# A change to a kernel

A Trainium2 kernel in raw Bass. Each change is traced through the code before it is run; then its result is given, and at the end why.

## The inputs

From the reference program:

~~~python
kernel_name = 'mk_cond_resid_d2_seqx_r8_5d1e61'
~~~

The reference program's inputs, by name, type and shape:

~~~text
x: float32 [32, 32, 512]
itok_Bx16_0_63: int32 [32, 16]
itok_B_207_1644: int32 [32]
itok_B_0_7: int32 [32]
L0_cond_Wq: float32 [4096, 512]
L0_cond_Wk: float32 [1024, 512]
L0_cond_Wv: float32 [1024, 512]
L0_cond_Wo: float32 [512, 4096]
L0_cond_q_norm_w: float32 [128]
L0_cond_k_norm_w: float32 [128]
L0_cond_k_cache: float32 [64, 32, 8, 128]
L0_cond_v_cache: float32 [64, 32, 8, 128]
L1_cond_W: float32 [512, 512]
L1_cond_Wr: float32 [8, 512]
L1_cond_A: float32 [8, 16, 512]
L1_cond_B: float32 [8, 512, 16]
~~~

## The kernel

This version passes the check below. Parts that the changes do not touch are left out, as marked.

~~~python
from contextlib import ExitStack
import concourse.bass as bass
from concourse import mybir
ALU = mybir.AluOpType
ACT = mybir.ActivationFunctionType
AX = mybir.AxisListType
F32 = mybir.dt.float32
F32R = mybir.dt.float32r
I32 = mybir.dt.int32
BF16 = mybir.dt.bfloat16
P = 128
BATCH, SEQ, HID = 32, 32, 512
D, HQ, HK = 128, 32, 8
PAGES, PSIZE, NPP = 64, 32, 16
L = NPP * PSIZE
REP = HQ // HK
GK = 2
GROUPS = HK // GK
TILES = BATCH * SEQ // P
ROWS = P // SEQ
PAIRS = ROWS * GK
KC = HID // P
LC = L // P
PPC = P // PSIZE
KEYS = L + SEQ
SLOTS = 4
HALVES = 10
PARTS = GROUPS * HALVES + 4
NBLK = 3
# ... lines 30 to 33 left out
BIG = 1e30
E_, R_ = 8, 16
ER = E_ * R_
# ... lines 37 to 49 left out
def program(nc, xT, x, kv, wqkv, wo, block_table, seqlens, lang, qw, kw, inv_freq, w1T, aT, bT, out, y_dram):
    UNITS = 8
    UNIT_PAGES = PAGES // UNITS
    UNIT_TILES = range(1, 1 + UNITS // 2)
# ... lines 54 to 62 left out
    with ctx:
        sb = lambda n, s, d=F32: ctx.enter_context(nc.sbuf_tensor(n, s, d))
        pb = lambda n, s: ctx.enter_context(nc.psum_tensor(n, s, F32))
# ... lines 66 to 78 left out
        sumsq = sb("sumsq", [P, NBLK, REP])
        meansq = sb("meansq", [P, NBLK, REP])
        rstd = sb("rstd", [P, REP])
# ... lines 82 to 84 left out
        v_own = sb("v_own", [P, ROWS, GK * D])
        qT_hi = sb("qT_hi", [P, GK, ROWS, REP, SEQ], F32R)
        qT_lo = sb("qT_lo", [P, GK, ROWS, REP, SEQ], F32R)
        v_rows = sb("v_rows", [P, ROWS, LC, GK * D])
# ... lines 89 to 97 stand in the diff
        pT = sb("pT", [P, L + P])
        oT_hi = sb("oT_hi", [P, GQ, P], F32R)
        oT_lo = sb("oT_lo", [P, GQ, P], F32R)
        mask = sb("mask", [P, ROWS, KEYS], BF16)
        y_tile = sb("y_tile", [P, HID])
        ident = sb("ident", [P, P])
# ... lines 104 to 108 left out
        minus_half = sb("minus_half", [P, REP])
        eps = sb("eps", [P, REP])
# ... lines 111 to 120 left out
        SX = pb("SX", [P, 1024])
        PT = pb("PT", [P, 1024])
        O = pb("O", [P, 512])
        KT = pb("KT", [P, 512])
        PROJ = pb("PROJ", [P, 512])
        MISC = pb("MISC", [P, 512])
        names = ("pos_in row_in row_ready consts_in lang_in bt_in ident_ready iota_ready setup trig const_ready idx_ready v_zero "
                 "stage0_in stage1_in w1_in w_hi_ready w_lo_ready xT_in x_hi_ready x_ready y_init y_in y_added y_stored "
                 "proj_done raw_ready sq_ready ms_ready pow_ready uv_ready sum_ready rot_ready table_ready "
                 "kT_new_done kT_new_hi_ready kT_new_ready slots_ready q_turned qT_hi_ready qT_ready v_own_ready "
                 "ku_done ku_hi ku_ready ku_stored list_ready list_stored pages_in pages_read mask_made mask_stored mask0_in mask1_in "
                 "s_done min_ready exp_done rden_ready probs_ready "
                 "pT_done pT_ready pv_done o_hi_ready o_ready y_done "
                 "l1_turned l1_thi l1_tlo l1_h l1_hcopy l1_g l1_e l1_gh l1_ghT l1_ghThi l1_ghTlo "
                 "l1_base l1_sum l1_out trig_w step_idx_ready base_ready warm").split()
        sm = {n: sem(n) for n in names}
        kv_in = [sem(f"kv{b}_in") for b in range(ROWS)]
        kp_in = [sem(f"kp{b}_in") for b in range(ROWS)]
        kn_in = [sem(f"kn{k}_in") for k in range(2)]
        kn0_in = [sem(f"kn0_in{c}") for c in range(4)]
        l1_y_in = [sem(f"l1_y{b}_in") for b in range(ROWS)]
# ... lines 142 to 154 stand in the diff
        lower = raw[:, 64:128].rearrange("p (e f) -> p e f", e=E_)
        rank = raw[:, 128:192].rearrange("p (t e) -> p t e", t=TILES)
        gate = raw[:, 192:256].rearrange("p (t e) -> p t e", t=TILES)
# ... lines 158 to 168 left out
        wide = [SX[:, 0:512], SX[:, 512:1024], PT[:, 0:512], PT[:, 512:1024], O[:, :], KT[:, :]]
        narrow = [PROJ, MISC]
        y_turned = lambda t: lambda c: (wo_hi[:, t, c * P:(c + 1) * P], wo_lo[:, t, c * P:(c + 1) * P])
        SX_AT = 512 - 9 * SEQ
        score_parts = ((0, 9), (9, NPP + 1))
# ... lines 174 to 179 stand in the diff
            return src, [dst[:, :, z, :, :].rearrange("p q h s -> p h q s") for z in range(2)]
        def unit_split(u, startup):
# ... lines 182 to 198 stand in the diff
            group(GROUPS - 1, True)
        def fetch_page(eng, b, j, reg):
            at = eng.snap(reg, min_val=0, max_val=(GROUPS * PAGES - 1) * PAGE_BYTES)
            eng.dma_start(kT[:, b, j, :, :, :].rearrange("p z h s -> p (z h s)").bitcast(U8),
# ... lines 203 to 207 left out
        WO_FIRST = 2 * NBLK
# ... lines 209 to 237 left out
        def table_parts(t):
            c, s = ((a[:, t, :] if isinstance(t, int) else a[:, bass.ds(t, 1), :].rearrange("p a n -> p (a n)"))
                    for a in (cos, sin))
            for z in range(2):
                for f in range(2):
                    cols = slice(f * 64, (f + 1) * 64)
# ... lines 244 to 248 left out
        def _(sp):
            for s in credits:
                sp.sem_inc(s, CREDIT)
# ... lines 252 to 255 left out
            def load_half(g, m):
                src = (wqkv[bass.ds(g * NBLK + m // 2, 1), :, :] if m < WO_FIRST
# ... lines 258 to 261 left out
            def next_half(g, m):
                sp.wait_ge(sm["w_lo_ready"], g * HALVES + m - 1)
                sp.nop(nofuse=True)
                load_half(g, m)
            def load_l1(m):
                sp.wait_ge(sm["w_lo_ready"], GROUPS * HALVES + m - 1)
                if m < 2:
                    dst, src = stage[:, m, :, :], w1T.rearrange("p (c n) -> p c n", c=KC)[:, 2 * m:2 * m + 2, :]
                else:
                    dst, src = l1_stage(m), aT.rearrange("p (c n) -> p c n", c=KC) if m == 2 else bT[:, :]
                sp.dma_start(dst, src).then_inc(sm["stage1_in" if m % 2 else "stage0_in"], 16)
            def load_x(i, tn):
                sp.wait_ge(sm["x_ready"], i)
                sp.nop(nofuse=True)
                sp.dma_start(x_raw[:, :, :], xT[bass.ds(tn, 1), :, :].rearrange("a p n -> p (a n)")
                             .rearrange("p (c n) -> p c n", c=KC)).then_inc(sm["xT_in"], 16)
            def load_list(i):
                sp.dma_start(pages[:, :], page_dram[bass.ds(i, 1), :]).then_inc(sm["pages_in"], 16)
            def read_pages(i, half):
                sp.wait_ge(sm["pages_in"], (i + 1) * 16)
                sp.nop(nofuse=True)
                sp.reg_load(page, pages[0:1, half * 2 * NPP:(half + 1) * 2 * NPP]
                            .rearrange("a (b j) -> a b j", b=2)[:, :, 0:SP_PAGES])
            def load_pages(i, b):
                sp.wait_ge(sm["s_done"], (i - 1) * PAIRS + b * GK + GK)
                sp.nop(nofuse=True)
# ... lines 288 to 296 stand in the diff
                             .rearrange("(c p) n -> p c n", p=P)).then_inc(kn_in[k], 16)
            def store_unit(n, g, u, startup):
                sp.wait_ge(sm["ku_ready"], n + 1)
                sp.nop(nofuse=True)
                src = unit_split(u, startup)
                sp.dma_start(kT_dram[bass.ds(g * PAGES + u * UNIT_PAGES, UNIT_PAGES), :, :].rearrange("q d n -> d q n"),
                             src.rearrange("p q z h s -> p q (z h s)").bitcast(F32)).then_inc(sm["ku_stored"], 16)
            def load_mask(i, t, half):
                sp.wait_ge(sm["min_ready"], CREDIT + (i - 1) * PAIRS + half * PAIRS // 2 + PAIRS // 2)
                sp.nop(nofuse=True)
                rows = mask_dram[bass.ds(t * ROWS + 2 * half, 2), :].rearrange("(a b) n -> a (b n)", a=1)
                sp.dma_start(mask[:, 2 * half:2 * half + 2, :].rearrange("p b n -> p (b n)"),
                             rows.to_broadcast([P, 2 * KEYS])).then_inc(sm["mask1_in" if half else "mask0_in"], 16)
            sp.dma_start(pages_i, block_table.to_broadcast([P, BATCH * NPP])).then_inc(sm["bt_in"], 16)
            for c in range(4):
                sp.dma_start(v_rows[:, c, :, :], kv[c * 4 * P:(c + 1) * 4 * P, 0:GK * D].rearrange("(c p) n -> p c n", p=P)
                             ).then_inc(kn0_in[c], 16)
            sp.dma_start(x_raw[:, :, :], xT[0, :, :].rearrange("p (c n) -> p c n", c=KC)).then_inc(sm["xT_in"], 16)
            load_half(0, 0)
            load_half(0, 1)
# ... lines 317 to 328 stand in the diff
                sp.wait_ge(sm["w_lo_ready"], half + 1)
                load_half(0, 4 + half)
            sp.wait_ge(sm["mask_stored"], 16)
            for half in range(2):
                sp.dma_start(mask[:, 2 * half:2 * half + 2, :].rearrange("p b n -> p (b n)"),
                             mask_dram[2 * half:2 * half + 2, :].rearrange("(a b) n -> a (b n)", a=1)
                             .to_broadcast([P, 2 * KEYS])).then_inc(sm["mask1_in" if half else "mask0_in"], 16)
            sp.wait_ge(sm["ku_stored"], 16 * UNITS)
# ... lines 337 to 342 stand in the diff
                    sp.wait_ge(sm["x_ready"], 1)
                    sp.dma_start(x_raw[:, :, :], xT[1, :, :].rearrange("p (c n) -> p c n", c=KC)).then_inc(sm["xT_in"], 16)
# ... lines 345 to 352 stand in the diff
                i = g * TILES + t
                fixed = isinstance(t, int)
                last = final and fixed and t == TILES - 1
# ... lines 356 to 362 stand in the diff
                sp.wait_ge(sm["y_stored"], (i + 1) * 16)
# ... lines 364 to 372 stand in the diff
                if not last:
                    read_pages(i + 1, 0)
                    load_pages(i + 1, 0)
                if fixed and t == 0:
# ... lines 377 to 379 left out
                if not last:
                    load_mask(i + 1, tn, 0)
                if fixed and t == 0:
                    next_half(g, WO_FIRST + 3)
                if not last:
# ... lines 385 to 390 stand in the diff
                    read_pages(i + 1, 1)
                    load_pages(i + 1, 2)
                if ending:
                    next_half(g + 1, WO_FIRST + 1)
                if not final and fixed and t == TILES - 2:
# ... lines 396 to 398 left out
                if not last:
                    load_pages(i + 1, 3)
                    if not (final and fixed and t == TILES - 2):
                        sp.wait_ge(sm["pages_read"], i + 2)
                        sp.nop(nofuse=True)
                        load_list(i + 2)
                    load_mask(i + 1, tn, 1)
                if not final and fixed and t == TILES - 2:
# ... lines 407 to 409 left out
                if fixed and t == TILES - 3:
# ... lines 411 to 413 left out
                    else:
                        sp.wait_ge(sm["ku_stored"], (g + 2) * 16 * UNITS)
                        sp.nop(nofuse=True)
                        next_half(g + 1, 0)
# ... lines 418 to 423 stand in the diff
                    for b in range(ROWS):
                        if b < ROWS - 1:
                            sp.wait_ge(sm["pv_done"], CREDIT + i * PAIRS + b * GK + GK)
# ... lines 427 to 434 left out
                sp.wait_ge(sm["y_added"], CREDIT + i + 1)
                sp.nop(nofuse=True)
# ... lines 437 to 445 left out
        def _(pe):
            xs = lambda c: (x_hi[:, c, :], x_lo[:, c, :])
            def proj(i, k, part, wcount):
# ... lines 449 to 453 left out
                if first % 2 == 0:
                    pe.wait_ge(sm["w_lo_ready"], wcount + 2 * k + (first + n - 1) // 2 + 1)
# ... lines 456 to 469 left out
            def turn_q(i, h):
                pe.wait_ge(sm["rot_ready"], i * NBLK + 2 + h)
                if h == 0:
                    pe.wait_ge(sm["kT_new_ready"], i + 1)
                else:
                    pe.wait_ge(sm["raw_ready"], i * NBLK + NBLK)
                dst = PROJ if h else MISC
                for r in range(REP):
                    tr = nc.tensor.transpose(dst[:, r * P:(r + 1) * P], q_rot[:, h, r * D:(r + 1) * D], ident[:, :])
                tr.then_inc(sm["q_turned"], 1)
            def q_of(b, h):
                return tuple(q[:, h, b, :, :].rearrange("p r s -> p (r s)") for q in (qT_hi, qT_lo))
            def score(i, p):
                b, h = p // GK, p % GK
                n = i * PAIRS + p
                if p < GK:
                    pe.wait_ge(sm["qT_ready"], i * GK + p + 1)
                if p % SLOTS == 0:
                    pe.wait_ge(sm["slots_ready"], i * 2 + p // SLOTS + 1)
                if h == 0:
                    pe.wait_ge(kp_in[b], (i + 1) * 16 * NPP)
                pe.wait_ge(sm["min_ready"], CREDIT + n)
                q_hi, q_lo = q_of(b, h)
                for j0, j1 in score_parts:
                    k_hi, k_lo = (kT[:, b, j0:j1, z, h, :] for z in range(2))
                    mm = three_pass(SX[:, SX_AT + j0 * SEQ:SX_AT + j1 * SEQ], lambda c: (q_hi, q_lo), lambda c: (k_hi, k_lo), 1, 0, 0)
                mm.then_inc(sm["s_done"], 1)
            def turn_probs(i, p):
# ... lines 498 to 519 stand in the diff
                if h == 0 and first == 0:
                    pe.wait_ge(sm["y_added"], CREDIT + i)
                pe.wait_ge(sm["w_lo_ready"], wcount + 2 * h)
                pe.wait_ge(sm["o_ready"], CREDIT + i * PAIRS + PAIRS - GK + h + 1)
                mm = three_pass(MISC[:, :], lambda c: (oT_hi[:, c, :], oT_lo[:, c, :]),
                                lambda c: (wo_hi[:, c, :], wo_lo[:, c, :]), n, h * REP + first, GQ - 1)
                if h == GK - 1 and first + n == REP:
# ... lines 527 to 529 left out
            for u in range(UNITS):
                pe.wait_ge(kn0_in[u // 2], 16)
                if u >= 6:
                    pe.wait_ge(sm["ku_ready"], u - 5)
                turn_unit(wide[u % 6], v_rows[:, u // 2, 2 * (u % 2):2 * (u % 2) + 2, :])
            for half in halves:
                proj(0, 0, half, 0)
# ... lines 537 to 549 stand in the diff
                end_of_group = fixed and t == TILES - 1
                last = final and end_of_group
                wcount = g * HALVES + (HALVES if end_of_group else 0)
                fill = [[(0, c) for c in range(KC)], [(1, 0), (1, 1)], [(1, 2), (1, 3)],
                        [(2, 0), (2, 1)], [(2, 2), (2, 3)], [], [], []]
                for p in range(PAIRS):
                    turn_probs(i, p)
                    u = unit_at(t, p)
                    if u is not None and not final:
# ... lines 559 to 570 stand in the diff
                    if not last and p == 3:
                        pe.wait_ge(sm["y_added"], CREDIT + i)
# ... lines 573 to 585 stand in the diff
                for c in range(KC):
                    tr = nc.tensor.transpose(wide[t % 6][:, c * P:(c + 1) * P], y_of(t)[:, c * P:(c + 1) * P], ident[:, :])
                tr.then_inc(sm["l1_turned"], 1)
            def down(t):
# ... lines 590 to 592 left out
                three_pass(narrow[t % 2][:, 0:ER + E_], y_turned(t),
                           lambda c: (w_hi[:, 1, c, 0:ER + E_], w_lo[:, 1, c, 0:ER + E_]), KC, 0, KC - 1
# ... lines 595 to 599 left out
            def turn_gh(t):
# ... lines 601 to 603 left out
                nc.tensor.transpose(narrow[t % 2][:, 0:P], gh[:, t, :], ident[:, :]).then_inc(sm["l1_ghT"], 1)
# ... lines 605 to 611 left out
            pe.wait_ge(sm["w_lo_ready"], PARTS)
            pe.wait_ge(sm["min_ready"], CREDIT + GROUPS * TILES * PAIRS)
            pe.wait_ge(sm["o_ready"], CREDIT + GROUPS * TILES * PAIRS)
            for t in range(TILES):
                if t % 2 == 0:
                    pe.wait_ge(l1_y_in[t // 2], 16)
                if t == TILES - 1:
                    pe.wait_ge(sm["y_added"], CREDIT + GROUPS * TILES)
# ... lines 620 to 622 left out
                if t == 2:
                    pe.wait_ge(sm["y_added"], CREDIT + GROUPS * TILES)
# ... lines 625 to 639 left out
        def _(act):
            act.dma_start(seq_i[:, :], seqlens.to_broadcast([P, BATCH])).then_inc(sm["pos_in"], 16)
            act.dma_start(freq[:, :], inv_freq.to_broadcast([P, D // 2])).then_inc(sm["pos_in"], 16)
            act.dma_start(row_i[:, :], seqlens.rearrange("a b -> b a")).then_inc(sm["row_in"], 16)
            act.dma_start(norm_w[:, 0, :], qw.to_broadcast([P, D])).then_inc(sm["consts_in"], 16)
            act.dma_start(norm_w[:, 1, :], kw.to_broadcast([P, D])).then_inc(sm["consts_in"], 16)
            act.dma_start(lang_i[:, :], lang.to_broadcast([P, BATCH])).then_inc(sm["lang_in"], 16)
            page = [act.alloc_register(f"act_page{j}") for j in range(ROWS * ACT_PAGES)]
            def read_pages(i):
# ... lines 649 to 651 left out
                act.sem_inc(sm["pages_read"], 1)
# ... lines 653 to 655 left out
            def take_unit(n, u, ps, startup):
# ... lines 657 to 661 left out
                nc.scalar.activation(hi, src, ACT.Copy).then_inc(sm["ku_hi"], 1)
# ... lines 663 to 667 left out
            def take_block(i, k):
                act.wait_ge(sm["sq_ready"], i * NBLK + k)
                act.wait_ge(sm["proj_done"], i * NBLK + k + 1)
                act.wait_ge(sm["uv_ready"], i * NBLK + k)
                if k == 0:
                    nc.scalar.activation(raw[:, 0:GK * D], PROJ[:, 0:GK * D], ACT.Copy)
                    act.wait_ge(sm["v_own_ready"], i)
                    nc.scalar.activation(v_next[:, :], PROJ[:, GK * D:512], ACT.Copy).then_inc(sm["raw_ready"], 1)
                else:
                    nc.scalar.activation(raw[:, :], PROJ[:, :], ACT.Copy).then_inc(sm["raw_ready"], 1)
            def square_block(i, k):
                act.wait_ge(sm["raw_ready"], i * NBLK + k + 1)
                act.wait_ge(sm["ms_ready"], i * NBLK + k)
                n = GK if k == 0 else REP
                for r in range(n):
                    sq = nc.scalar.activation(squares[:, r * D:(r + 1) * D], raw[:, r * D:(r + 1) * D], ACT.Square,
                                              accum_out=sumsq[:, k, r:r + 1])
                sq.then_inc(sm["sq_ready"], 1)
            def keep_v(i):
                act.wait_ge(sm["raw_ready"], i * NBLK + 1)
                act.wait_ge(sm["pv_done"], CREDIT + i * PAIRS)
# ... lines 689 to 693 left out
            def take_kT_new(i):
                act.wait_ge(sm["kT_new_done"], i + 1)
                act.wait_ge(sm["slots_ready"], 2 * i)
                nc.scalar.activation(k_new[:, :, 0, :, :].rearrange("p b h s -> p h b s"),
                                     K_NEW.rearrange("p (h b s) -> p h b s", h=GK, b=ROWS), ACT.Copy
                                     ).then_inc(sm["kT_new_hi_ready"], 1)
            def fill_slots(i, half):
                act.wait_ge(sm["kT_new_ready"], i + 1)
                if not (isinstance(i, int) and i == 0):
                    act.wait_ge(sm["s_done"], (i - 1) * PAIRS + (half + 1) * (PAIRS // 2))
                bs = slice(2 * half, 2 * half + 2)
                nc.scalar.activation(kT[:, bs, NPP, :, :, :].rearrange("p b z h s -> p b (z h s)"),
                                     k_new[:, bs, :, :, :].rearrange("p b z h s -> p b (z h s)"), ACT.Copy
                                     ).then_inc(sm["slots_ready"], 1)
            def take_qT(i, h):
                act.wait_ge(sm["q_turned"], i * GK + h + 1)
                src = PROJ if h else MISC
                nc.scalar.activation(qT_hi[:, h, :, :, :].rearrange("p b r s -> p r b s"),
                                     src[:, :].rearrange("p (r b s) -> p r b s", r=REP, b=ROWS), ACT.Copy
                                     ).then_inc(sm["qT_hi_ready"], 1)
            def take_pT(i, p):
                act.wait_ge(sm["pT_done"], i * PAIRS + p + 1)
# ... lines 716 to 730 stand in the diff
                nc.scalar.activation(hi, src, ACT.Copy).then_inc(sm["w_hi_ready"], 1)
            def round_weights(g, t, p, final):
                for m in range(HALVES):
# ... lines 734 to 737 left out
                    if own:
                        act.wait_ge(sm["y_done"], CREDIT + g * TILES)
                    else:
                        act.wait_ge(sm["proj_done"], (g + 1) * TILES * NBLK - NBLK + m // 2 + 1)
                    round_half(group * HALVES, m, half_parts(m)[0], stage[:, m % 2, :, :])
                for m in range(4):
                    if final and (t, p) == L1_HI_AT[m]:
                        act.wait_ge(sm["proj_done"], GROUPS * TILES * NBLK - NBLK + max(m - 1, 0) + 1)
                        round_half(GROUPS * HALVES, m, l1_parts(m)[0], l1_stage(m))
            act.wait_ge(sm["setup"], 1)
            nc.scalar.activation(warm[:, :], half_pi[:, 0:1], ACT.Sin).then_inc(sm["warm"], 1)
            def startup_block(k, in_count, src):
                for half in range(2):
# ... lines 751 to 753 left out
                    nc.scalar.activation(w_hi[:, k, c:c + 2, :], src(half), ACT.Copy).then_inc(sm["w_hi_ready"], 1)
            for u in range(UNITS):
                take_unit(u, u, wide[u % 6], True)
            act.wait_ge(sm["xT_in"], 16)
            nc.scalar.activation(x_hi[:, :, :], x_raw[:, :, :], ACT.Copy).then_inc(sm["x_hi_ready"], 1)
# ... lines 759 to 763 left out
            nc.scalar.activation(warm[:, :], half_pi[:, 0:1], ACT.Exp).then_inc(sm["warm"], 1)
            take_block(0, 0)
            square_block(0, 0)
            startup_block(2, 48, lambda half: stage[:, half, :, :])
            take_block(0, 1)
# ... lines 769 to 774 stand in the diff
            take_qT(0, 0)
            take_block(0, 2)
            square_block(0, 2)
            for b in range(1, ROWS):
                load_pages(b, 0, ACT_PAGES)
            exponent(0, 0)
            act.dma_start(y_dram[:, :], x[:, :]).then_inc(sm["y_init"], 16)
            take_qT(0, 1)
# ... lines 783 to 788 stand in the diff
                ending = isinstance(t, int) and t == TILES - 1
                def next_pages(p):
                    if p == 0:
                        if ending:
                            act.wait_ge(sm["ku_stored"], (g + 2) * 16 * UNITS)
                            act.nop(nofuse=True)
                        read_pages(i + 1)
                    if p % GK == 0:
                        act.wait_ge(sm["s_done"], i * PAIRS + p + GK)
                        act.nop(nofuse=True)
                    load_pages(p // GK, p % GK * (ACT_PAGES // GK), ACT_PAGES // GK)
                for p in range(PAIRS):
# ... lines 801 to 830 stand in the diff
            def take_h(t):
                act.wait_ge(sm["l1_h"], t + 1)
                nc.scalar.activation(h_all[:, t, :], narrow[t % 2][:, 0:ER + E_], ACT.Copy).then_inc(sm["l1_hcopy"], 1)
            for t in range(TILES):
                act.wait_ge(sm["l1_turned"], t + 1)
                if t == 0:
                    act.wait_ge(sm["y_done"], CREDIT + GROUPS * TILES)
                nc.scalar.activation(wo_hi[:, t, :], wide[t % 6], ACT.Copy).then_inc(sm["l1_thi"], 1)
# ... lines 839 to 843 left out
            nc.scalar.activation(expo, lg, ACT.Exp).then_inc(sm["l1_e"], 1)
            for t in range(TILES):
                act.wait_ge(sm["l1_ghT"], t + 1)
                nc.scalar.activation(x_hi[:, t % 4, :], narrow[t % 2][:, 0:P], ACT.Copy).then_inc(sm["l1_ghThi"], 1)
        @block.vector
        def _(dve):
# ... lines 850 to 855 left out
            def rest_half(n, m, lo, hi, src):
                dve.wait_ge(sm["w_hi_ready"], n + m + 1)
                dve.wait_ge(sm["w_lo_ready"], n + m)
                V.tensor_tensor(lo, src, hi.bitcast(F32), ALU.subtract).then_inc(sm["w_lo_ready"], 1)
# ... lines 860 to 874 left out
            def split_x(i):
                dve.wait_ge(sm["xT_in"], (i + 1) * 16)
                if not (isinstance(i, int) and i == 0):
                    dve.wait_ge(sm["proj_done"], i * NBLK)
                    V.tensor_copy(x_hi[:, :, :], x_raw[:, :, :]).then_inc(sm["x_hi_ready"], 1)
                dve.wait_ge(sm["x_hi_ready"], i + 1)
                V.tensor_tensor(x_lo[:, :, :], x_raw[:, :, :], x_hi[:, :, :].bitcast(F32), ALU.subtract
                                ).then_inc(sm["x_ready"], 1)
            def rotate(i, k):
# ... lines 884 to 887 left out
                n, tc = (GK, 2) if k == 0 else (REP, 0)
                w = n * D
                V.tensor_tensor(rope_u[:, 0:w].rearrange("p (r d) -> p r d", d=D), raw[:, 0:w].rearrange("p (r d) -> p r d", d=D),
                                table[:, tc:tc + 1, :].to_broadcast([P, n, D]), ALU.mult)
                r4 = lambda a: a[:, 0:w].rearrange("p (r f d) -> p r f d", r=n, f=2)
                V.scalar_tensor_tensor(r4(rope_v)[:, :, 0, :], r4(raw)[:, :, 1, :], -1.0,
                                       table[:, tc + 1:tc + 2, 0:64].to_broadcast([P, n, 64]), ALU.mult, ALU.mult)
                V.tensor_tensor(r4(rope_v)[:, :, 1, :], r4(raw)[:, :, 0, :],
                                table[:, tc + 1:tc + 2, 64:128].to_broadcast([P, n, 64]), ALU.mult
                                ).then_inc(sm["uv_ready"], 1)
            def mean_square(i, k):
                n = GK if k == 0 else REP
                dve.wait_ge(sm["sq_ready"], i * NBLK + k + 1)
                V.scalar_tensor_tensor(meansq[:, k, 0:n], sumsq[:, k, 0:n], 1.0 / D, eps[:, 0:n], ALU.mult, ALU.add
                                       ).then_inc(sm["ms_ready"], 1)
            def minimum(i, p):
# ... lines 904 to 925 stand in the diff
                V.tensor_tensor(lo, src, hi.bitcast(F32), ALU.subtract).then_inc(sm["o_ready"], 1)
            def rest_unit(n, u, ps, startup):
                dve.wait_ge(sm["ku_hi"], n + 1)
                src, (hi, lo) = unit_views(ps, unit_split(u, startup))
                V.tensor_tensor(lo, src, hi.bitcast(F32), ALU.subtract).then_inc(sm["ku_ready"], 1)
            def rest_kT_new(i):
                dve.wait_ge(sm["kT_new_hi_ready"], i + 1)
                V.tensor_tensor(k_new[:, :, 1, :, :].rearrange("p b h s -> p h b s"),
                                K_NEW.rearrange("p (h b s) -> p h b s", h=GK, b=ROWS),
                                k_new[:, :, 0, :, :].rearrange("p b h s -> p h b s").bitcast(F32), ALU.subtract
                                ).then_inc(sm["kT_new_ready"], 1)
            def rest_qT(i, h):
                dve.wait_ge(sm["qT_hi_ready"], i * GK + h + 1)
                turned = lambda q: q[:, h, :, :, :].rearrange("p b r s -> p r b s")
                src = PROJ if h else MISC
                V.tensor_tensor(turned(qT_lo), src[:, :].rearrange("p (r b s) -> p r b s", r=REP, b=ROWS),
                                turned(qT_hi).bitcast(F32), ALU.subtract).then_inc(sm["qT_ready"], 1)
            def add_y(i, dst):
                dve.wait_ge(sm["y_done"], CREDIT + i + 1)
# ... lines 945 to 976 left out
            for dst, a, w in first_table:
                V.tensor_tensor(dst, a, w, ALU.mult).then_inc(sm["table_ready"], 1)
# ... lines 979 to 1002 left out
            rest_kT_new(0)
            rest_qT(0, 0)
            rotate(0, 2)
            dve.wait_ge(sm["w_lo_ready"], 4)
            V.memset(probs[:, :, KEYS:L + P], 0.0)
            minimum(0, 0)
            mean_square(0, 2)
            sum_first(2)
            normalise(0, 0)
            dve.wait_ge(sm["sum_ready"], 3)
            dve.wait_ge(sm["pow_ready"], 3)
            scale_first(2)
# ... lines 1015 to 1053 stand in the diff
            walk_tiles(dve, body)
            for t in range(TILES):
                dve.wait_ge(sm["l1_thi"], t + 1)
# ... lines 1057 to 1064 left out
            te = [P, TILES, E_]
            tee = [P, TILES, E_, E_]
            ex = expert[:, :]
            gating(V.tensor_tensor(gate, ex.rearrange("p (a e) -> p a e", a=1).to_broadcast(te),
                                   lang_t[:, :].rearrange("p (t a) -> p t a", a=1).to_broadcast(te), ALU.is_equal))
            gating(V.scalar_tensor_tensor(lg, gate, 5.0, h_all[:, :, ER:ER + E_], ALU.mult, ALU.add))
# ... lines 1071 to 1105 left out
        def _(pool):
            G = nc.gpsimd
            G.memset(ident[:, :], 0.0).then_inc(sm["ident_ready"], 1)
# ... lines 1109 to 1133 left out
            def make_table(i, tn):
                pool.wait_ge(sm["uv_ready"], i * NBLK)
                for dst, a, w in table_parts(tn):
                    G.tensor_tensor(dst, a, w, ALU.mult).then_inc(sm["table_ready"], 1)
# ... lines 1138 to 1166 left out
            G.memset(mask_row[:, L:KEYS], 0.0).then_inc(sm["row_ready"], 1)
# ... lines 1168 to 1172 left out
            G.tensor_scalar(in_page2[:, :], in_page[:, :], 2.0, 1.0, ALU.mult, ALU.add).then_inc(sm["idx_ready"], 1)
# ... lines 1174 to 1177 left out
            for j in range(PPC):
                q = slice(j * PSIZE, (j + 1) * PSIZE)
                G.tensor_scalar(row_base[q, :], pages_f[q, :].rearrange("p (a j) -> p a j", j=PPC)[:, :, j],
                                float(2 * PSIZE), in_page2[q, 0:1], ALU.mult, ALU.add).then_inc(sm["idx_ready"], 1)
            pool.wait_ge(sm["idx_ready"], 2 + PPC)
            take_indices(0, 0, ROWS, 1)
            pool.wait_ge(sm["ku_done"], UNITS)
            gather(0, 0, LC)
            G.memset(v_own[:, :, :], 0.0).then_inc(sm["v_zero"], 1)
# ... lines 1187 to 1194 left out
            def body(g, t, final):
                i = g * TILES + t
                fixed = isinstance(t, int)
                last = final and fixed and t == TILES - 1
                tn = 0 if fixed and t == TILES - 1 else t + 1
                def next_values(b, first=0, n=LC):
                    pool.wait_ge(sm["pv_done"], CREDIT + i * PAIRS + b * GK + GK)
# ... lines 1202 to 1212 left out
                pool.wait_ge(sm["pv_done"], CREDIT + i * PAIRS)
# ... lines 1214 to 1270 left out
~~~

## The check

Each version is built for the chip and then run in the instruction-level simulator with its race detector on. The run must end, and the outputs must be finite and agree with the reference within bounds. A version can fail by a data race, a semaphore race, a deadlock, NaN or inf, wrong values, a read of memory that it has not written, or a refusal by the build. The simulator fills memory that was never written with NaN and refuses most reads of bytes that still belong to an earlier tile.

## Change 1, to the kernel above

~~~diff
--- before.py
+++ after.py
@@ -89,9 +89,8 @@
         kT = sb("kT", [P, ROWS, NPP + 1, 2, GK, PSIZE], F32R)
         k_new = sb("k_new", [P, ROWS, 2, GK, SEQ], F32R)
         pages = sb("pages", [1, ROWS * NPP], I32)
-        soft = sb("soft", [P, 2 * KEYS + 2 * (L + P)])
-        scores = soft[:, 0:2 * KEYS].rearrange("p (a n) -> p a n", a=2)
-        probs = soft[:, 2 * KEYS:].rearrange("p (a n) -> p a n", a=2)
+        soft = sb("soft", [P, 4 * (L + P)])
+        probs = soft[:, :].rearrange("p (a n) -> p a n", a=4)
         min_all = sb("min_all", [P, PAIRS])
         den = sb("den", [P, PAIRS])
         rden = sb("rden", [P, PAIRS])
@@ -142,13 +141,13 @@
         freq = y_tile[:, 288:288 + D // 2]
         seq_i = y_tile.bitcast(I32)[:, 352:352 + BATCH]
         lang_i = y_tile.bitcast(I32)[:, 384:384 + BATCH]
-        CREDIT = 1
+        CREDIT = 2
         credits = [sm[n] for n in ("o_ready", "y_added", "min_ready", "exp_done", "y_done", "pv_done")]
         v_half = kv.rearrange("n (z m) -> (n z) m", z=2)
         y_flat = v_rows[:, :, :, :].rearrange("p b c n -> p (b c n)").rearrange("p (t n) -> p t n", t=TILES)
         y_of = lambda t: y_flat[:, t, :] if t < 6 else q_rot[:, t - 6, :]
-        h_all = probs[:, :, :].rearrange("p a n -> p (a n)")[:, 0:TILES * (ER + E_)].rearrange("p (t n) -> p t n", t=TILES)
-        gh = scores[:, :, :].rearrange("p a n -> p (a n)")[:, 0:TILES * ER].rearrange("p (t n) -> p t n", t=TILES)
+        h_all = soft[:, 0:TILES * (ER + E_)].rearrange("p (t n) -> p t n", t=TILES)
+        gh = soft[:, TILES * (ER + E_):TILES * (2 * ER + E_)].rearrange("p (t n) -> p t n", t=TILES)
         pair_gt = rope_u[:, :].rearrange("p (t e f) -> p t e f", t=TILES, e=E_)
         pair_eq = rope_v[:, :].rearrange("p (t e f) -> p t e f", t=TILES, e=E_)
         lg = raw[:, 0:64].rearrange("p (t e) -> p t e", t=TILES)
@@ -174,6 +173,7 @@
         def new_rows(b):
             return slice(L - b * SEQ, L - b * SEQ + P)
         K_NEW = MISC[:, 0:GK * P]
+        o_bank = lambda p: (O, KT)[p % 2]
         kn = [stage[:, 0, k, :].rearrange("p (c n) -> p c n", c=2) for k in range(2)]
         def unit_views(ps, dst):
             src = ps.rearrange("p (h q s) -> p h q s", h=GK, q=UNIT_PAGES)
@@ -182,17 +182,18 @@
             w = (wo_hi if u < 4 else wo_lo)[:, 2 * (u % 4):2 * (u % 4) + 2, :] if startup else stage[:, 1, :, :].bitcast(F32R)
             return w.rearrange("p a n -> p (a n)").rearrange("p (q z h s) -> p q z h s", q=UNIT_PAGES, z=2, h=GK)
         UNIT_AT = (2, 6)
+        t_turns = lambda t: not isinstance(t, int) or t in UNIT_TILES
         def unit_at(t, p):
-            if isinstance(t, int) or p not in UNIT_AT:
+            if isinstance(t, int) and t not in UNIT_TILES or p not in UNIT_AT:
                 return None
             return 2 * t - 2 + UNIT_AT.index(p)
         u_half = UNIT_AT.index
         def walk_tiles(eng, body):
             def group(g, final):
                 body(g, 0, final)
-                with eng.Fori(1, 1 + UNITS // 2) as t:
+                with eng.Fori(1, UNITS // 2) as t:
                     body(g, t, final)
-                for t in range(1 + UNITS // 2, TILES):
+                for t in range(UNITS // 2, TILES):
                     body(g, t, final)
             with eng.Fori(0, GROUPS - 1) as g:
                 group(g, False)
@@ -288,9 +289,6 @@
                 for j in range(SP_PAGES):
                     fetch_page(sp, b, j, page[b % 2 * SP_PAGES + j])
             def load_kn(n, g, u, k):
-                if k == 0:
-                    sp.wait_ge(sm["w_lo_ready"], g * HALVES)
-                    sp.nop(nofuse=True)
                 sp.wait_ge(sm["ku_done"], n - 1)
                 sp.nop(nofuse=True)
                 sp.dma_start(kn[k], kv[bass.ds(g * TOKENS_CACHED + u * (2 * P), 2 * P), 0:GK * D]
@@ -317,12 +315,12 @@
             sp.dma_start(w1_stage, wqkv[1, :, :].rearrange("p (c n) -> p c n", c=KC)).then_inc(sm["w1_in"], 16)
             sp.wait_ge(sm["mask_made"], 1)
             sp.dma_start(mask_dram[:, :], y_tile.bitcast(BF16)[0:BATCH, 0:KEYS]).then_inc(sm["mask_stored"], 16)
-            for u in range(UNITS):
-                store_unit(u, 0, u, True)
             sp.wait_ge(sm["list_ready"], GROUPS)
             for half in range(2):
                 sp.dma_start(page_dram[half * 2 * TILES:(half + 1) * 2 * TILES, :].rearrange("(a t) n -> a (t n)", a=1),
                              lists[half]).then_inc(sm["list_stored"], 16)
+            for u in range(UNITS):
+                store_unit(u, 0, u, True)
             sp.wait_ge(sm["list_stored"], 32)
             load_list(0)
             for half in range(2):
@@ -337,6 +335,9 @@
             for b in range(ROWS):
                 if b % 2 == 0:
                     read_pages(0, b // 2)
+                if b == 2:
+                    sp.wait_ge(sm["pages_read"], 1)
+                    load_list(1)
                 for j in range(SP_PAGES):
                     fetch_page(sp, b, j, page[b % 2 * SP_PAGES + j])
                 if b == 0:
@@ -345,8 +346,6 @@
                 if b == 2:
                     next_half(0, 6)
                     next_half(0, 7)
-            sp.wait_ge(sm["pages_read"], 1)
-            load_list(1)
             sp.wait_ge(sm["y_init"], 16)
             sp.wait_ge(sm["trig"], 2 + ROWS)
             def body(g, t, final):
@@ -356,7 +355,7 @@
                 before_last = final and fixed and t == TILES - 2
                 gn, tn = next_tile(g, t)
                 ending = not final and fixed and t == TILES - 1
-                turning = not final and not fixed
+                turning = not final and t_turns(t)
                 n_unit = UNITS + g * UNITS
                 if not (final and fixed and t >= TILES - 2):
                     load_x(i + 2, (t + 2) % TILES if fixed else t + 2)
@@ -364,9 +363,6 @@
                 sp.nop(nofuse=True)
                 sp.dma_start(y_tile[:, :], y_rows[bass.ds(t, 1), :, :].rearrange("a p n -> p (a n)")
                              ).then_inc(sm["y_in"], 16)
-                if turning:
-                    for k in range(2):
-                        load_kn(n_unit + 2 * t - 2 + k, g + 1, 2 * t - 2 + k, k)
                 if ending:
                     sp.wait_ge(sm["ku_stored"], (g + 2) * 16 * UNITS)
                     sp.nop(nofuse=True)
@@ -385,6 +381,8 @@
                     load_pages(i + 1, 1)
                 if turning:
                     store_unit(n_unit + 2 * t - 2, g + 1, 2 * t - 2, False)
+                    if not fixed:
+                        load_kn(n_unit + 2 * t, g + 1, 2 * t, 0)
                 if ending:
                     next_half(g + 1, WO_FIRST)
                 if not last:
@@ -418,6 +416,13 @@
                         next_half(g + 1, 1)
                 if turning:
                     store_unit(n_unit + 2 * t - 1, g + 1, 2 * t - 1, False)
+                    if not fixed:
+                        load_kn(n_unit + 2 * t + 1, g + 1, 2 * t + 1, 1)
+                if not final and fixed and t == 0:
+                    sp.wait_ge(sm["w_lo_ready"], (g + 1) * HALVES)
+                    sp.nop(nofuse=True)
+                    for k in range(2):
+                        load_kn(n_unit + k, g + 1, k, k)
                 if not final and fixed and t == TILES - 2:
                     next_half(g + 1, 4)
                 if last:
@@ -498,22 +503,22 @@
                 b = p // GK
                 pe.wait_ge(sm["probs_ready"], i * PAIRS + p + 1)
                 for c in range(LC):
-                    nc.tensor.transpose(PT[:, c * P:(c + 1) * P], probs[:, p % 2, c * P:(c + 1) * P], ident[:, :])
-                nc.tensor.transpose(PT[:, L:L + P], probs[:, p % 2, new_rows(b)], ident[:, :]
+                    nc.tensor.transpose(PT[:, c * P:(c + 1) * P], probs[:, p % 4, c * P:(c + 1) * P], ident[:, :])
+                nc.tensor.transpose(PT[:, L:L + P], probs[:, p % 4, new_rows(b)], ident[:, :]
                                     ).then_inc(sm["pT_done"], 1)
             def weigh(i, p):
                 b, h = p // GK, p % GK
                 pe.wait_ge(sm["pT_ready"], i * PAIRS + p + 1)
-                pe.wait_ge(sm["o_ready"], CREDIT + i * PAIRS + p)
+                pe.wait_ge(sm["o_ready"], CREDIT + i * PAIRS + p - 1)
                 if p == 0:
                     pe.wait_ge(sm["v_own_ready"], i + 1)
                 if h == 0:
                     pe.wait_ge(kv_in[b], (i + 1) * 16 * LC)
                 cols = slice(h * D, (h + 1) * D)
                 for c in range(LC):
-                    nc.tensor.matmul(O[:, 0:P], v_rows[:, b, c, h * D:(h + 1) * D], pT[:, c * P:(c + 1) * P],
+                    nc.tensor.matmul(o_bank(p)[:, 0:P], v_rows[:, b, c, h * D:(h + 1) * D], pT[:, c * P:(c + 1) * P],
                                      start=c == 0, stop=False)
-                nc.tensor.matmul(O[:, 0:P], v_own[:, b, cols], pT[:, L:L + P], start=False, stop=True
+                nc.tensor.matmul(o_bank(p)[:, 0:P], v_own[:, b, cols], pT[:, L:L + P], start=False, stop=True
                                  ).then_inc(sm["pv_done"], 1)
             def project_out(i, h, part, wcount):
                 first, n = part
@@ -537,13 +542,14 @@
             for half in halves:
                 proj(0, 1, half, 0)
             turn_k(0)
+            turn_q(0, 0)
             for half in halves:
                 proj(0, 2, half, 0)
-            turn_q(0, 0)
             pe.wait_ge(sm["ku_ready"], UNITS)
             score(0, 0)
             turn_q(0, 1)
             score(0, 1)
+            score(0, 2)
             def body(g, t, final):
                 i = g * TILES + t
                 fixed = isinstance(t, int)
@@ -559,12 +565,16 @@
                         pe.wait_ge(kn_in[u_half(p)], (g * (UNITS // 2) + t) * 16)
                         pe.wait_ge(sm["ku_ready"], UNITS + g * UNITS + u)
                         pe.nop(nofuse=True)
+                        pe.wait_ge(sm["o_ready"], CREDIT + i * PAIRS + p)
+                        pe.nop(nofuse=True)
                         turn_unit(KT[:, :], kn[u_half(p)])
                     if not last and p == 5:
                         turn_q(i + 1, 0)
-                    if p + 2 < PAIRS:
-                        score(i, p + 2)
-                    elif p + 2 == PAIRS and not last:
+                    if p < 4:
+                        score(i, p + 3)
+                    elif p == 5:
+                        score(i, 7)
+                    elif p == 6 and not last:
                         score(i + 1, 0)
                     for k, c in fill[p] if not last else []:
                         proj(i + 1, k, (c, 1), wcount)
@@ -573,13 +583,19 @@
                         turn_k(i + 1)
                     if p == PAIRS - 1:
                         project_out(i, 0, (0, REP // 2), g * HALVES + WO_FIRST + 2)
+                    u = unit_at(t, p - 1)
+                    if u is not None and not final:
+                        pe.wait_ge(sm["ku_ready"], UNITS + g * UNITS + u + 1)
+                        pe.nop(nofuse=True)
                     weigh(i, p)
                 if not last:
                     turn_q(i + 1, 1)
                 project_out(i, 0, (REP // 2, REP // 2), g * HALVES + WO_FIRST + 2)
+                if not last:
+                    score(i + 1, 1)
                 project_out(i, 1, (0, REP // 2), g * HALVES + WO_FIRST + 2)
                 if not last:
-                    score(i + 1, 1)
+                    score(i + 1, 2)
                 project_out(i, 1, (REP // 2, REP // 2), g * HALVES + WO_FIRST + 2)
             walk_tiles(pe, body)
             def turn_y(t):
@@ -716,15 +732,16 @@
                 nc.scalar.activation(pT[:, :], PT[:, 0:L + P], ACT.Copy).then_inc(sm["pT_ready"], 1)
             def take_o_hi(i, p):
                 b, h = p // GK, p % GK
+                src = o_bank(p)[:, 0:P]
                 act.wait_ge(sm["pv_done"], CREDIT + i * PAIRS + p + 1)
                 if p == 0:
                     act.wait_ge(sm["y_done"], CREDIT + i)
                 nc.scalar.activation(oT_hi[:, h * REP:(h + 1) * REP, b * SEQ:(b + 1) * SEQ],
-                                     O[:, 0:P].rearrange("p (r s) -> p r s", r=REP), ACT.Copy
+                                     src.rearrange("p (r s) -> p r s", r=REP), ACT.Copy
                                      ).then_inc(sm["o_hi_ready"], 1)
             def exponent(i, p):
                 act.wait_ge(sm["min_ready"], CREDIT + i * PAIRS + p + 1)
-                nc.scalar.activation(probs[:, p % 2, 0:KEYS], scores[:, p % 2, :], ACT.Exp, bias=min_all[:, p:p + 1],
+                nc.scalar.activation(probs[:, p % 4, 0:KEYS], probs[:, p % 4, 0:KEYS], ACT.Exp, bias=min_all[:, p:p + 1],
                                      scale=-1.0, accum_out=den[:, p:p + 1]).then_inc(sm["exp_done"], 1)
             def round_half(n, m, hi, src):
                 act.wait_ge(sm["stage1_in" if m % 2 else "stage0_in"], (n // 2 + m // 2 + 1) * 16)
@@ -769,6 +786,7 @@
             square_block(0, 1)
             take_kT_new(0)
             fill_slots(0, 0)
+            fill_slots(0, 1)
             act.wait_ge(sm["ku_stored"], 16 * UNITS)
             read_pages(0)
             load_pages(0, 0, ACT_PAGES)
@@ -783,6 +801,7 @@
             act.wait_ge(sm["v_zero"], 1)
             keep_v(0)
             exponent(0, 1)
+            exponent(0, 2)
             def body(g, t, final):
                 i = g * TILES + t
                 last = final and isinstance(t, int) and t == TILES - 1
@@ -801,30 +820,32 @@
                     take_pT(i, p)
                     if not last:
                         next_pages(p)
-                    if not last and p in (1, 3, 6):
-                        square_block(i + 1, (1, 3, 6).index(p))
+                    if not last and p == 5:
+                        take_qT(i + 1, 0)
+                    if p < 4:
+                        exponent(i, p + 3)
+                    if not last and p in (0, 2, 4):
+                        take_block(i + 1, p // 2)
+                    take_o_hi(i, p)
+                    if p == 5:
+                        exponent(i, 7)
+                    if not last and p in (1, 3, 5):
+                        square_block(i + 1, p // 2)
                     if not last and p == 3:
                         take_kT_new(i + 1)
                     if not last and p == 5:
-                        take_qT(i + 1, 0)
-                    if p + 2 < PAIRS:
-                        exponent(i, p + 2)
-                    elif p + 2 == PAIRS and not last:
-                        exponent(i + 1, 0)
-                    if p == 1:
-                        fill_slots(i, 1)
-                    if not last and p == 5:
                         fill_slots(i + 1, 0)
-                    if not last and p in (0, 2, 4):
-                        take_block(i + 1, (0, 2, 4).index(p))
-                    take_o_hi(i, p)
                     u = unit_at(t, p)
                     if u is not None and not final:
                         take_unit(UNITS + g * UNITS + u, u, KT[:, :], False)
+                    if not last and p == 6:
+                        exponent(i + 1, 0)
                     if not last and p == PAIRS - 1:
                         take_qT(i + 1, 1)
                         keep_v(i + 1)
+                        fill_slots(i + 1, 1)
                         exponent(i + 1, 1)
+                        exponent(i + 1, 2)
                     if isinstance(t, int):
                         round_weights(g, t, p, final)
             walk_tiles(act, body)
@@ -904,22 +925,20 @@
                 n = i * PAIRS + p
                 b = p // GK
                 dve.wait_ge(sm["s_done"], n + 1)
-                if not (isinstance(n, int) and n < 2):
-                    dve.wait_ge(sm["exp_done"], CREDIT + n - 1)
                 if p % 4 == 0:
                     dve.wait_ge(sm["mask1_in" if p else "mask0_in"], (i + 1) * 16)
                 dve.nop(nofuse=True)
-                V.tensor_tensor_reduce(scores[:, p % 2, :], SX[:, SX_AT:SX_AT + KEYS], mask[:, b, :], 1.0, BIG,
+                V.tensor_tensor_reduce(probs[:, p % 4, 0:KEYS], SX[:, SX_AT:SX_AT + KEYS], mask[:, b, :], 1.0, BIG,
                                        ALU.add, ALU.min, min_all[:, p:p + 1]).then_inc(sm["min_ready"], 1)
             def normalise(i, p):
                 dve.wait_ge(sm["exp_done"], CREDIT + i * PAIRS + p + 1)
                 V.reciprocal(rden[:, p:p + 1], den[:, p:p + 1]).then_inc(sm["rden_ready"], 1)
                 dve.wait_ge(sm["rden_ready"], i * PAIRS + p + 1)
-                V.tensor_tensor(probs[:, p % 2, 0:KEYS], probs[:, p % 2, 0:KEYS], rden[:, p:p + 1].to_broadcast([P, KEYS]), ALU.mult
+                V.tensor_scalar(probs[:, p % 4, 0:KEYS], probs[:, p % 4, 0:KEYS], rden[:, p:p + 1], None, ALU.mult
                                 ).then_inc(sm["probs_ready"], 1)
             def take_o(i, p):
                 b, h = p // GK, p % GK
-                src = O[:, 0:P].rearrange("p (r s) -> p r s", r=REP)
+                src = o_bank(p)[:, 0:P].rearrange("p (r s) -> p r s", r=REP)
                 hi = oT_hi[:, h * REP:(h + 1) * REP, b * SEQ:(b + 1) * SEQ]
                 lo = oT_lo[:, h * REP:(h + 1) * REP, b * SEQ:(b + 1) * SEQ]
                 dve.wait_ge(sm["o_hi_ready"], i * PAIRS + p + 1)
@@ -1015,39 +1034,48 @@
             split_x(1)
             rest_qT(0, 1)
             minimum(0, 1)
+            minimum(0, 2)
             def body(g, t, final):
                 i = g * TILES + t
                 fixed = isinstance(t, int)
                 last = final and fixed and t == TILES - 1
                 for p in range(PAIRS):
-                    if p + 1 < PAIRS:
-                        normalise(i, p + 1)
-                    elif not last:
+                    if p == 0:
+                        normalise(i, 1)
+                    if p < 4:
+                        minimum(i, p + 3)
+                        normalise(i, p + 2)
+                    if p == 4:
+                        normalise(i, 6)
+                    if not last and p == 5:
+                        rest_qT(i + 1, 0)
+                    if p == 5:
+                        minimum(i, 7)
+                    if p == 6:
+                        normalise(i, 7)
+                        if not last:
+                            minimum(i + 1, 0)
+                    if not last and p == 7:
                         normalise(i + 1, 0)
-                    if p + 2 < PAIRS:
-                        minimum(i, p + 2)
-                    elif p + 2 == PAIRS and not last:
-                        minimum(i + 1, 0)
                     if not last:
                         if p in (1, 2, 4):
                             rotate(i + 1, p // 2)
-                        if p == 3:
-                            rest_kT_new(i + 1)
                         if p in (1, 3):
                             mean_square(i + 1, p // 2)
-                        if p == 5:
-                            rest_qT(i + 1, 0)
                     take_o(i, p)
+                    if not last and p == 3:
+                        rest_kT_new(i + 1)
+                    if not last and p == 5:
+                        mean_square(i + 1, 2)
+                        if not (final and fixed and t >= TILES - 2):
+                            split_x(i + 2)
                     u = unit_at(t, p)
                     if u is not None and not final:
                         rest_unit(UNITS + g * UNITS + u, u, KT[:, :], False)
-                    if not last and p == 6:
-                        mean_square(i + 1, 2)
-                        if not (final and fixed and t >= TILES - 2):
-                            split_x(i + 2)
                     if not last and p == PAIRS - 1:
                         rest_qT(i + 1, 1)
                         minimum(i + 1, 1)
+                        minimum(i + 1, 2)
                     if fixed:
                         rest_weights(g, t, p, final)
                 add_y(i, y_of(TILES - 1) if last else y_tile[:, :])
~~~

### Trace

1. Hunks in order.
- `soft` is now four slots of 640 fp32; `scores` is gone; `probs` uses `p % 4`.
- `CREDIT` goes from 1 to 2; `h_all`, `gh` are re-cut from `soft`.
- `o_bank(p)` alternates O and KT.
- Tile 4 leaves the `Fori` and stays a turning tile.
- SP: `load_kn` is prefetched; `store_unit` follows the list stores; `load_list(1)` moves into the start-up loop at `b == 2`.
- PE: scores run three ahead; `weigh` waits on `o_ready` one lower; new waits around `turn_unit`.
- ACT: in-place `exponent`; `fill_slots`, `square_block`, `take_qT` moved.
- DVE: `minimum` loses its `exp_done` wait and writes `probs`; `normalise` uses `tensor_scalar`; the body is reordered.

2. Sizes. `soft` grows from 2368 to 2560 fp32, 768 bytes per partition; the total cannot be formed. `h_all` takes 0:1088, `gh` 1088:2112, disjoint and inside 2560.

3. Is the move of `load_list(1)` safe? It overwrites `pages`. In the new order at `b == 2`, SP runs `read_pages(0, 1)`, then `wait_ge(pages_read, 1)`, then the DMA. The `reg_load` is issued before the DMA on the same sequencer; the Trainium skill does not say when a register load has finished reading. The wait on `pages_read` covers ACT's read only. In the body the sequence is also `read_pages(i + 1, 1)`, wait, `load_list(i + 2)`, with more instructions between. This remains a possible report, not a certain one. For deadlock: ACT's `read_pages(0)` needs `ku_stored` 128 and the list load, both issued earlier by SP. ACT first runs `fill_slots(0, 1)`, which needs only `kT_new_ready` 1; DVE's `rest_kT_new(0)` needs only `take_kT_new(0)`. No cycle there.

4. `pages_in` counting. `read_pages(0, 1)` waits for 16 before `load_list(1)` is issued, so 16 can only come from list 0.

5. Does `minimum(n)` overwrite a slot still in use? Slot `n % 4` was last read by PE `turn_probs(n-4)`, and by ACT `exponent(n-4)`. `minimum(n)` waits `s_done >= n+1`. On PE, `score(i, p+3)` comes in trip p, after `turn_probs(p-1)`; `score(i, 7)` at p=5 follows turn 3; `score(i+1, 0)` at p=6 follows turn 4; `score(i+1, 1)` and `score(i+1, 2)` follow turn 7. The tensor-engine page states that matmuls complete in program order, so `s_done` covers those reads. `turn_probs(n-4)` waited `probs_ready`, which follows `normalise` and `exp_done`. The removed wait is replaced by that chain.

6. In-place chain with `CREDIT` 2. `exponent(n)` waits `min_ready >= 2+n+1`, the write of minimum n. `normalise` waits `exp_done >= 2+n+1`. `score(n)` waits `min_ready >= 2+n`, so SX is free. The arithmetic shifts with the credit. `weigh(0, 0)` waits `o_ready >= 1`, met by credit 2; `weigh(n)` from n = 2 on needs `take_o(n-2)`, which read the previous pair in the same bank. A bf16-free fp32 pointer scalar `rden` is legal for `tensor_scalar`.

7. Zero tails. `V.memset(probs[:, :, KEYS:L + P], 0.0)` now covers all four slots, columns 544:640, and no increment follows it. `new_rows(0)` is 512:640, read by `turn_probs(0, 0)` after `probs_ready` 1, a later DVE increment. Slots 2 and 3 are read after still later ones.

8. KT shared between units and odd pairs. `turn_unit` at p=2 waits `o_ready >= CREDIT+n`, so `take_o(n-1)` on KT is done, and ACT's `take_o_hi` before it. `weigh(3)` waits `ku_ready >= ...u+1`, so the unit has left KT. `unit_at(t, -1)` returns None. At start-up `wide[5]` is KT, and `pe.wait_ge(ku_ready, UNITS)` precedes the body. The layer-1 phase waits the full `o_ready`. Each reuse of KT has its line.

9. `kn` loads. At t=0, after `w_lo_ready >= (g+1)*10`, units 0 and 1 load. At t=1..3, `load_kn(n_unit+2t)` waits `ku_done >= n-1`: units through n-2 are turned, and n-2 is the last reader of that half. t=4 loads nothing. That makes four loads per half per group, matching PE's `(g*4+t)*16`.

10. Deadlock in the steady body? DVE p=0: `normalise(1)`, `minimum(3)`, `normalise(2)`, `take_o(0)`. PE p=0: turn 0, `score(3)`, `proj(0, *)`, `weigh(0)`. ACT p=0: `take_pT`, `next_pages(0)`, `exponent(3)`, `take_block(0)`, `take_o_hi(0)`. All are met in order. At p=5, PE `turn_q(i+1, 0)` precedes `score(7)`; ACT `take_qT` precedes `take_o_hi(5)`; DVE `rest_qT` precedes `minimum(7)`. `rot_ready` for block 1 comes from Pool lines that are left out; its inputs `rotate(1)` and `mean_square(1)` come at p=2 and p=3. `fill_slots(i+1, 1)` at p=7 needs `s_done` (i+1)*8, given at p=5; `score(i+1, 1)` and `score(i+1, 2)` need no ACT step later than that. SP's `load_pages(i+1, 0)` feeds `score(i+1, 0)`, row 1 feeds `score(i+1, 2)`: ACT's `next_pages(2)`, `next_pages(3)` and SP come well before.

11. SP against `score(i+1, 2)`. `y_done` now follows it. It needs `kp_in[1]` complete; SP's `load_pages(i+1, 1)` comes before the `y_added` wait. DVE `minimum(i+1, 2)` precedes `add_y` and uses mask half 0, loaded earlier. No cycle.

12. PROJ and MISC. `turn_q(i+1, 1)` waits `raw_ready` for block 2. `proj(0, 2)` now follows `turn_q(0, 0)`, on different banks; the waits of `proj` are left out. Does `project_out(i, 0, ...)` at p=7 overwrite MISC while `rest_qT(i+1, 0)` reads? `score(i+1, 0)` at p=6 waited `qT_ready`. Does `take_qT(i+1, 0)` at p=5 overwrite `qT_hi` head 0 while a score reads it? The last head-0 reader is `score(i, 6)` at p=3, before `turn_q` on PE. `score(i, 7)` reads head 1, rewritten after `turn_q(i+1, 1)`.

13. `raw` and `sumsq`. `take_block(k)` waits `sq_ready` and `uv_ready`; `square_block(1)` at p=1 is block 0, before `take_block(1)` at p=2. `rest_kT_new` at the end of p=3 is met before `turn_q` at p=5. `take_kT_new(i+1)` waits `slots_ready >= 2(i+1)`; both fills of tile i are done earlier.

14. `pT` and PT. `take_pT(p)` overwrites `pT`, read by `weigh(p-1)`, which precedes `turn_probs(p)` on PE; `pT_done` orders it. PT reuse follows `pT_ready`.

15. Semaphore ambiguity. `min_all[:, p]` rewrite: `minimum(n+8)` follows `normalise(n)` on DVE, which waited `exp_done`. `split_x(i+2)` at p=5 waits `proj_done` for tile i+1, complete at p=4. `pages_read` 1 now waits earlier, with ACT's second increment dependent on list 1.

16. Weighing. No certain fault appears in the printed lines. The riskiest new accesses are the KT reuse, closed by the `o_ready` and `ku_ready` waits of step 8, and the `probs` slot overwrite, closed by `s_done`. The open points are the `pages` overwrite right after SP's `reg_load`, the reordered Pool interplay in omitted lines, and 768 extra bytes. A pass is the likeliest result, with a data race next.

Verdict before the run: it passes the check (chance of passing: 60 in 100).

### Result

The version passed the check. It also gave the right result on a Trainium2 chip.

## Why change 1 passed

A near version failed with a data race:

~~~text
PsumBankConflict: PSUM bank conflict (core 0): PE WRITE(KT) and the earlier DVE READ(KT) both use PSUM bank 5, partitions 0-31, and nothing orders them: the earlier instruction is DVE instruction #161 and engine PE is only synchronized with DVE instructions through #154.
Prior Instruction I-9727 : DVE TensorTensor wait:S[ku_hi]>=R[DVE_tmp_9724] out=[dt.float32r@stage_set+1088:[[2048, 128], [32, 2], [128, 8], [1, 32]]] in=[dt.float32@KT_set:[[512, 128], [1, 512]], dt.float32@stage_set+1024:[[2048, 128], [32, 2], [128, 8], [1, 32]]] op=AluOpType.subtract  update:S[ku_ready]++1
[cut]
~~~

From that version to this one:

~~~diff
--- before.py
+++ after.py
@@ -584,4 +584,8 @@
                     if p == PAIRS - 1:
                         project_out(i, 0, (0, REP // 2), g * HALVES + WO_FIRST + 2)
+                    u = unit_at(t, p - 1)
+                    if u is not None and not final:
+                        pe.wait_ge(sm["ku_ready"], UNITS + g * UNITS + u + 1)
+                        pe.nop(nofuse=True)
                     weigh(i, p)
                 if not last:
~~~

The change lets odd pairs accumulate in KT, through `o_bank = lambda p: (O, KT)[p % 2]`, while KT still receives the turned units at p = 2 and p = 6 of a turning tile. `weigh` at p = 3 and p = 7 therefore writes the bank that `take_unit` and `rest_unit` read.

`weigh`'s own wait, `o_ready >= CREDIT + i * PAIRS + p - 1`, reaches only `take_o(i, p - 2)`. On DVE, `rest_unit` comes after `take_o(i, p - 1)`, so that wait cannot cover it. The added `pe.wait_ge(sm["ku_ready"], UNITS + g * UNITS + u + 1)` does. For g = 0, t = 1, u = 0 it asks for 9: eight start-up units plus this one. `rest_unit` itself waits on `ku_hi`, so ACT's read is covered too.

Without those lines the message names an unordered DVE subtract that waits on `ku_hi`, reads KT and increments `ku_ready`, which is `rest_unit`. The message is cut before it names the PE write. In the tile body the only other PE write of KT is `turn_unit`, which already waits on `ku_ready` for every earlier unit, so the write is `weigh`'s matmul. The rule comes from the Trainium skill, "PSUM — Partial Sum Buffer": two engines on one bank and quadrant collide, so a semaphore must separate them. Before the change `weigh` wrote only O.

The trace in hindsight. The forecast was right. Step 8 decided it: it named the `ku_ready` wait before `weigh(3)`, the line the failing version lacks.

Step 10's count of `s_done` holds: the counter stands at 8i + 3 when tile i begins, gains four at p = 0 to 3 and one at p = 5, and so stands at 8i + 8 there.

Step 10 rested on left-out Pool lines for `rot_ready`, step 12 on the left-out waits of `proj`. The pass settles the 768 bytes and shows no race reported on `pages`; the right chip result does not prove the `reg_load` order on every run.

To carry over. When a change adds a second user to a PSUM bank, list every reader of the bank's previous contents on each engine. Check that the new writer waits on the increment of the last reader, or on an increment that proves that read done, and not only on the counter of its own series.
